# A sortedness test on the destination indices and a run-time fallback on GpSimd that takes the segment maximum edge by edge

A Trainium2 kernel in raw Bass, reviewed for correctness before it was run.

## The reference

~~~python
import numpy as np
import jax
import jax.numpy as jnp
def _softmax(x, axis=-1):
    return jax.nn.softmax(x, axis=axis)
def _gelu(x):
    return jax.nn.gelu(x, approximate=True)
def _silu(x):
    return jax.nn.silu(x)
def _sigmoid(x):
    return jax.nn.sigmoid(x)
def _layernorm(x, axis=-1, eps=1e-05):
    m = jnp.mean(x, axis=axis, keepdims=True)
    v = jnp.var(x, axis=axis, keepdims=True)
    return (x - m) / jnp.sqrt(v + eps)
def _scatter_add(tgt, idx, src, axis=0):
    return tgt.at[idx].add(src)
def _segment_sum(src, seg, n):
    return jax.ops.segment_sum(src, seg, n)
kernel_name = 'mk_gnn_preln_d1_gnn_r8_0cdbfd'
def setup_inputs(seed: int=0):
    np.random.seed(seed)
    _w = jnp.asarray
    def _rec_inputs():
        import jax
        import jax.numpy as jnp
        _gk = jax.random.key(seed)
        x = -0.0008691 + 1 * jax.random.normal(jax.random.fold_in(_gk, 1), (6250, 128), jnp.float32)
        _s = jax.random.randint(jax.random.fold_in(_gk, 2), (100000,), 0, 6250, jnp.int32)
        _d = jax.random.randint(jax.random.fold_in(_gk, 3), (100000,), 0, 6250, jnp.int32)
        _loop = jnp.arange(6250, dtype=jnp.int32)
        src = jnp.concatenate([_s, _d, _loop])
        dst = jnp.concatenate([_d, _s, _loop])
        _o = jnp.argsort(dst, stable=True)
        src = src[_o]
        dst = dst[_o]
        return (x, src, dst)
    x, src, dst = _rec_inputs()
    def _L0_gnn_setup():
        import jax, jax.numpy as jnp
        import numpy as np
        N_NODES = 1250
        N_EDGES = 80000
        IN_CH = 128
        OUT_CH = 128
        key = jax.random.key(seed)
        k1, k2, k3, k4 = jax.random.split(key, 4)
        x = jax.random.normal(k1, (N_NODES, IN_CH), dtype=jnp.float32)
        edge_index = jax.random.randint(k2, (2, N_EDGES), 0, N_NODES, dtype=jnp.int64)
        bound = 1.0 / np.sqrt(2 * IN_CH)
        W = jax.random.uniform(k3, (OUT_CH, 2 * IN_CH), dtype=jnp.float32, minval=-bound, maxval=bound)
        b = jax.random.uniform(k4, (OUT_CH,), dtype=jnp.float32, minval=-bound, maxval=bound)
        return {'x': x, 'W': W, 'b': b, 'edge_index': edge_index}
    _L0_gnn_all = _L0_gnn_setup()
    _L0_gnn_in = {k: v for k, v in _L0_gnn_all.items() if k in ('W', 'b')}
    del _L0_gnn_all
    return {'x': x, 'src': src, 'dst': dst, 'L0_gnn_W': _L0_gnn_in['W'], 'L0_gnn_b': _L0_gnn_in['b']}
def reference(x, src, dst, L0_gnn_W, L0_gnn_b):
    import jax
    import jax.numpy as jnp
    def _L0_gnn_ref(x, W, b, edge_index):
        import jax, jax.numpy as jnp
        import numpy as np
        N_NODES = 1250
        N_EDGES = 80000
        IN_CH = 128
        OUT_CH = 128
        src, dst = (edge_index[0], edge_index[1])
        x_i = x[dst]
        x_j = x[src]
        feat = jnp.concatenate([x_i, x_j - x_i], axis=-1)
        msg = feat @ W.T + b
        out = jax.ops.segment_max(msg, dst, num_segments=x.shape[0])
        return jnp.where(jnp.isfinite(out), out, 0.0)
    edge_index = jnp.stack([src, dst])
    h = jnp.maximum(_layernorm(x, axis=-1), 0.0)
    x = x + _L0_gnn_ref(h, L0_gnn_W, L0_gnn_b, edge_index)
    return x
_drawn_inputs = setup_inputs
def setup_inputs(seed=0):
    import zlib
    import numpy as np
    out = dict(_drawn_inputs(seed))
    spreads = {}
    factors = {}
    for name, (base, spread) in spreads.items():
        noise = np.random.default_rng([zlib.crc32(name.encode()), seed]).standard_normal(out[name].shape)
        drawn = base * np.exp(spread * noise) if base else spread * noise
        out[name] = jnp.asarray(drawn.astype(out[name].dtype))
    for name, factor in factors.items():
        out[name] = (out[name] * factor).astype(out[name].dtype)
    return out
~~~

## The kernel before

This version passed the check below.

~~~python
from contextlib import ExitStack
import concourse.bass as bass
from concourse import mybir
P = 128
F32 = mybir.dt.float32
BF16 = mybir.dt.bfloat16
I32 = mybir.dt.int32
ALU = mybir.AluOpType
ACT = mybir.ActivationFunctionType
AX = mybir.AxisListType
EPS = 1e-5
LOW = -3.0e38
GROUP = 8
STEPS = 12
SLOTS = 4
def edgeconv(nc, x, src, dst, W, b, out):
    nodes, D = x.shape
    edges = src.shape[0]
    tiles = -(-nodes // P)
    sizes = [4] + [GROUP] * ((tiles - 4 - 5) // GROUP)
    sizes += [tiles - sum(sizes) - 2, 2] if tiles - sum(sizes) > 2 else [tiles - sum(sizes)]
    spans = [(sum(sizes[:g]), sum(sizes[:g + 1])) for g in range(len(sizes))]
    groups = len(spans)
    full = nodes // P
    rest = nodes - full * P
    cols = -(-edges // P)
    turns = cols // (STEPS * SLOTS)
    FULL_TURN = [STEPS] * SLOTS
    left = cols - turns * STEPS * SLOTS
    LAST_TURN = [min(STEPS, left - i) for i in range(0, left, STEPS)]
    blocks_all = turns * SLOTS + len(LAST_TURN)
    steps_all = cols + blocks_all
    last_half = (blocks_all - 1) % 2
    tail = edges - (P - 1) * cols
    assert D == P and max(sizes) <= GROUP and 0 < tail <= cols and rest and tiles == full + 1
    assert turns > 2 and 0 < len(LAST_TURN) < SLOTS
    near = nc.dram_tensor("near_table", (tiles * P, D), F32, kind="Internal").ap()
    running = nc.dram_tensor("running_max", (P * cols + 1, D), F32, kind="Internal").ap()
    zero_row = P * cols
    running_by_part = running[0:P * cols, :].rearrange("(p t) d -> p t d", p=P)
    x_tiles = x[0:full * P, :].rearrange("(j p) d -> p j d", p=P)
    out_tiles = out[0:full * P, :].rearrange("(j p) d -> p j d", p=P)
    near_tiles = near.rearrange("(j p) d -> p j d", p=P)
    with ExitStack() as ctx:
        def sb(name, shape, dt):
            return ctx.enter_context(nc.sbuf_tensor(name, shape, dt))
        def sem(name):
            return ctx.enter_context(nc.semaphore(name))
        xs = sb("xs", [P, tiles, D], F32)
        hT = sb("hT", [P, tiles * P], F32)
        dense = sb("dense", [P, tiles, D], F32)
        xn = sb("xn", [P, 2, GROUP, D], F32)
        stats = sb("stats", [P, 2, GROUP, 6], F32)
        mv = sb("mv", [P, tiles, 2], F32)
        std = sb("std", [P, tiles], F32)
        rstd = sb("rstd", [P, tiles], F32)
        shift = sb("shift", [P, tiles], F32)
        w_sb = sb("w_sb", [P, 2 * D], F32)
        w_diff = sb("w_diff", [P, D], F32)
        wT = sb("wT", [P, 2, D], F32)
        bias = sb("bias", [P, D], F32)
        eps = sb("eps", [P, 1], F32)
        iota_i = sb("iota_i", [P, P], I32)
        part_i = sb("part_i", [P, 1], I32)
        iota_f = sb("iota_f", [P, P], F32)
        part_f = sb("part_f", [P, 1], F32)
        ident = sb("ident", [P, P], F32)
        step_down = sb("step_down", [P, P], F32)
        ones = sb("ones", [P, P], F32)
        last_row = sb("last_row", [P, P], F32)
        zero_f = sb("zero_f", [1, D], F32)
        zeros_b = sb("zeros_b", [P, P], BF16)
        src_sb = sb("src_sb", [P, cols], I32)
        dst_sb = sb("dst_sb", [P, cols], I32)
        dst_f = sb("dst_f", [P, cols], F32)
        fresh = sb("fresh", [P, cols], F32)
        lo_i = sb("lo_i", [P, cols], I32)
        lo = sb("lo", [P, cols], BF16)
        hi = sb("hi", [P, cols], BF16)
        before_i = sb("before_i", [P, 2], I32)
        before = sb("before", [P, 1], F32)
        run = sb("run", [P, 1], F32)
        linked = sb("linked", [P, 1], F32)
        linked_low = sb("linked_low", [P, 1], F32)
        whole = sb("whole", [P, 1], F32)
        whole_diag = sb("whole_diag", [P, P], F32)
        whole_low = sb("whole_low", [P, P], F32)
        mend_f = sb("mend_f", [P, 1], F32)
        mend_idx = sb("mend_idx", [P, 1], I32)
        idx = sb("idx", [P, SLOTS, STEPS], I32)
        rows = sb("rows", [P, max(tiles, SLOTS * STEPS), D], F32)
        fresh_blk = sb("fresh_blk", [P, 2, STEPS], F32)
        maxima = sb("maxima", [P, 2, STEPS, D], F32)
        le = sb("le", [P, 2, STEPS, P], BF16)
        eq = sb("eq", [P, 2, STEPS, tiles], BF16)
        counts = sb("counts", [P, tiles], F32)
        ends = sb("ends", [P, tiles], F32)
        upto = sb("upto", [P, tiles], F32)
        has_edges = sb("has_edges", [P, tiles], F32)
        last_f = sb("last_f", [P, tiles], F32)
        last_edge = sb("last_edge", [P, tiles], I32)
        tails_T = sb("tails_T", [P, P], F32)
        carried_T = sb("carried_T", [P, P + 1], F32)
        mend = sb("mend", [P, D], F32)
        mended = sb("mended", [P, D], F32)
        ps = ctx.enter_context(nc.psum_tensor("ps", [P, 8 * 512], F32))
        t_ps = [ps[:, i * 1024:(i + 1) * 1024] for i in range(2)]
        m_ps = [ps[:, 2048 + i * 1024:2048 + (i + 1) * 1024] for i in range(2)]
        def run_ps(h, t):
            at = (h * STEPS + t) * D
            return ps[:, at:at + D]
        iota_ps = ps[:, 6 * 512:6 * 512 + P]
        count_ps = ps[:, 7 * 512:7 * 512 + tiles]
        totals_ps = ps[:, 0:tiles]
        degree_ps = ps[:, 512:512 + tiles]
        tailT_ps = ps[:, 1024:1024 + P]
        carry_ps = ps[:, 1536:1536 + P]
        whole_ps = ps[:, 7 * 512 + 128:7 * 512 + 256]
        x_pad_set = sem("x_pad_set")
        edge_pad_set = sem("edge_pad_set")
        x_in = [sem(f"x_in{g}") for g in range(groups)]
        w_in = sem("w_in")
        bias_in = sem("bias_in")
        src_in = sem("src_in")
        dst_in = sem("dst_in")
        iota_set = sem("iota_set")
        dve_step = sem("dve_step")
        eps_set = sem("eps_set")
        ident_set = sem("ident_set")
        w_ready = sem("w_ready")
        wT_made = sem("wT_made")
        wT_ready = sem("wT_ready")
        var_ready = sem("var_ready")
        std_ready = sem("std_ready")
        rstd_ready = sem("rstd_ready")
        xn_pool = sem("xn_pool")
        xn_act = sem("xn_act")
        xn_dve = sem("xn_dve")
        xT_made = sem("xT_made")
        hT_ready = sem("hT_ready")
        near_made = sem("near_made")
        near_ready = sem("near_ready")
        near_out = sem("near_out")
        self_made = sem("self_made")
        self_ready = sem("self_ready")
        idx_in = [sem(f"idx_in{s}") for s in range(SLOTS)]
        block_begun = sem("block_begun")
        gathered = [sem(f"gathered{s}") for s in range(SLOTS)]
        chain = sem("chain")
        evacuated = sem("evacuated")
        maxima_out = [sem(f"maxima_out{h}") for h in range(2)]
        flags_ready = sem("flags_ready")
        counted = sem("counted")
        count_open = sem("count_open")
        count_done = sem("count_done")
        counts_ready = sem("counts_ready")
        totals_made = sem("totals_made")
        last_ready = sem("last_ready")
        mend_idx_ready = sem("mend_idx_ready")
        whole_ready = sem("whole_ready")
        whole_made = sem("whole_made")
        tailT_made = sem("tailT_made")
        carried_ready = sem("carried_ready")
        carry_made = sem("carry_made")
        mend_in = sem("mend_in")
        mended_ready = sem("mended_ready")
        mended_out = sem("mended_out")
        zero_set = sem("zero_set")
        zero_out = sem("zero_out")
        final_in = [sem(f"final_in{g}") for g in range(groups)]
        final_ready = sem("final_ready")
        out_done = sem("out_done")
        block = ctx.enter_context(nc.Block())
        CH = STEPS + 1
        def shares(g):
            a, z = spans[g]
            p = a + (z - a) // 4
            v = p + max(1, (z - a) // 3)
            return range(a, p), range(p, v), range(v, z)
        @block.sync
        def _(sp):
            sp.dma_start(xs[:, 0:spans[0][1], :], x_tiles[:, 0:spans[0][1], :]).then_inc(x_in[0], 16)
            for g in range(1, groups):
                a, z = spans[g]
                z = min(full, z)
                sp.dma_start(xs[:, a:z, :], x_tiles[:, a:z, :]).then_inc(x_in[g], 16)
            sp.wait_ge(x_pad_set, 1)
            sp.dma_start(xs[0:rest, full, :], x[full * P:nodes, :]).then_inc(x_in[groups - 1], 16)
            sp.wait_ge(edge_pad_set, 3)
            by_part = (P - 1) * cols
            sp.dma_start(src_sb[0:P - 1, :], src[0:by_part].rearrange("(p t) -> p t", t=cols)).then_inc(src_in, 16)
            sp.dma_start(src_sb[P - 1:P, 0:tail], src[by_part:edges][None, :]).then_inc(src_in, 16)
            sp.dma_start(dst_sb[0:P - 1, :], dst[0:by_part].rearrange("(p t) -> p t", t=cols)).then_inc(dst_in, 16)
            sp.dma_start(dst_sb[P - 1:P, 0:tail], dst[by_part:edges][None, :]).then_inc(dst_in, 16)
            sp.dma_start(before_i[1:P, :], bass.AP(dst.tensor, dst.offset + cols - 1,
                                                   [[cols, P - 1], [1, 2]])).then_inc(dst_in, 16)
            def indices(blk, s, n):
                sp.dma_start(idx[:, s, 0:n], src_sb[:, bass.ds(blk * STEPS, n)]).then_inc(idx_in[s], 16)
            def blocks(k, sizes, following):
                for s, n in enumerate(sizes):
                    blk = k * SLOTS + s
                    if s < len(following):
                        sp.wait_ge(chain, blk * CH + n + 1)
                        indices(blk + SLOTS, s, following[s])
                    sp.wait_ge(evacuated, blk + 1)
                    sp.dma_start(running_by_part[:, bass.ds(blk * STEPS, n), :],
                                 maxima[:, s % 2, 0:n, :]).then_inc(maxima_out[s % 2], 16)
            for g, (a, z) in enumerate(spans):
                if g == groups // 2:
                    sp.wait_ge(src_in, 32)
                    for s in range(SLOTS):
                        indices(s, s, STEPS)
                sp.wait_ge(near_ready, g + 1)
                sp.dma_start(near_tiles[:, a:z, :], dense[:, a:z, :]).then_inc(near_out, 16)
            sp.wait_ge(zero_set, 1)
            sp.dma_start(running[zero_row:zero_row + 1, :], zero_f[:, :]).then_inc(zero_out, 16)
            with sp.Fori(0, turns - 1) as k:
                blocks(k, FULL_TURN, FULL_TURN)
            blocks(turns - 1, FULL_TURN, LAST_TURN)
            blocks(turns, LAST_TURN, [])
            for g, (a, z) in enumerate(spans):
                sp.wait_ge(final_ready, g + 1)
                z = min(full, z)
                sp.dma_start(out_tiles[:, a:z, :], rows[:, a:z, :]).then_inc(out_done, 16)
            sp.dma_start(out[full * P:nodes, :], rows[0:rest, full, :]).then_inc(out_done, 16)
            sp.wait_ge(out_done, 16 * (groups + 1))
        @block.scalar
        def _(act):
            act.dma_start(w_sb[:, :], W).then_inc(w_in, 16)
            act.dma_start(bias[:, :], b[None, :].to_broadcast([P, D])).then_inc(bias_in, 16)
            act.wait_ge(wT_made, 1)
            nc.scalar.copy(wT[:, :, :].rearrange("p a d -> p (a d)"), t_ps[0][:, 0:2 * D]).then_inc(wT_ready, 1)
            def deviations(g):
                act.wait_ge(var_ready, g + 1)
                if g == 0:
                    act.wait_ge(eps_set, 1)
                at = slice(*spans[g])
                nc.scalar.activation(std[:, at], mv[:, at, 1], ACT.Sqrt, bias=eps[:, 0:1]).then_inc(std_ready, 1)
            def normalise(g):
                act.wait_ge(rstd_ready, g + 1)
                if g >= 2:
                    act.wait_ge(xT_made, g - 1)
                for j in shares(g)[2]:
                    last = nc.scalar.activation(xn[:, g % 2, j - spans[g][0], :], xs[:, j, :], ACT.Identity,
                                                bias=shift[:, j:j + 1], scale=rstd[:, j:j + 1])
                last.then_inc(xn_act, 1)
            def relu(g):
                a, z = spans[g]
                act.wait_ge(xT_made, g + 1)
                nc.scalar.activation(hT[:, a * P:z * P], t_ps[g % 2][:, 0:(z - a) * P], ACT.Relu).then_inc(hT_ready, 1)
            def near_copy(g):
                a, z = spans[g]
                act.wait_ge(near_made, g + 1)
                nc.scalar.copy(dense[:, a:z, :].rearrange("p j d -> p (j d)"),
                               m_ps[g % 2][:, 0:(z - a) * D]).then_inc(near_ready, 1)
            for g in range(groups + 2):
                if g < groups:
                    deviations(g)
                if 1 <= g <= groups:
                    relu(g - 1)
                if g < groups:
                    normalise(g)
                if g >= 2:
                    near_copy(g - 2)
            def blocks(k, first, sizes):
                for s, n in enumerate(sizes):
                    blk = k * SLOTS + s
                    h = s % 2
                    if not (first and s < 2):
                        act.wait_ge(maxima_out[h], (k * (SLOTS // 2) + s // 2) * 16)
                    act.wait_ge(chain, blk * CH + n + 1)
                    half = ps[:, h * STEPS * D:(h * STEPS + n) * D]
                    nc.scalar.copy(maxima[:, h, 0:n, :].rearrange("p t d -> p (t d)"), half).then_inc(evacuated, 1)
            blocks(0, True, FULL_TURN)
            with act.Fori(1, turns) as k:
                blocks(k, False, FULL_TURN)
            blocks(turns, False, LAST_TURN)
        @block.gpsimd
        def _(pool):
            nc.gpsimd.memset(xs[:, full, :], 0.0).then_inc(x_pad_set, 1)
            nc.gpsimd.memset(dst_sb[:, tail:cols], 64 * P - 1).then_inc(edge_pad_set, 1)
            nc.gpsimd.memset(src_sb[:, tail:cols], 0).then_inc(edge_pad_set, 1)
            nc.gpsimd.memset(before_i[:, :], -1).then_inc(edge_pad_set, 1)
            nc.gpsimd.iota(iota_i[:, :], [[1, P]], base=0, channel_multiplier=0).then_inc(iota_set, 1)
            nc.gpsimd.iota(part_i[:, :], [[0, 1]], base=0, channel_multiplier=1).then_inc(iota_set, 1)
            for g in range(groups):
                if len(shares(g)[0]):
                    pool.wait_ge(rstd_ready, g + 1)
                    if g >= 2:
                        pool.wait_ge(xT_made, g - 1)
                    for j in shares(g)[0]:
                        last = nc.gpsimd.tensor_scalar(xn[:, g % 2, j - spans[g][0], :], xs[:, j, :], mv[:, j, 0:1],
                                                       rstd[:, j:j + 1], ALU.subtract, ALU.mult)
                    last.then_inc(xn_pool, 1)
            pool.wait_ge(near_out, 16 * groups)
            def blocks(k, sizes):
                for s, n in enumerate(sizes):
                    pool.wait_ge(idx_in[s], k * 16 + 16)
                    pool.sem_inc(block_begun, 1)
                    for t in range(n):
                        nc.gpsimd.indirect_dma_start(
                            rows[:, s * STEPS + t, :], None, near[:, :],
                            bass.IndirectOffsetOnAxis(idx[:, s, t:t + 1], 0)).then_inc(gathered[s], 16)
            with pool.Fori(0, turns) as k:
                blocks(k, FULL_TURN)
            blocks(turns, LAST_TURN)
            pool.wait_ge(mend_idx_ready, 1)
            for h in range(2):
                pool.wait_ge(maxima_out[h], (blocks_all + 1 - h) // 2 * 16)
            nc.gpsimd.indirect_dma_start(mend[:, :], None, running[:, :],
                                         bass.IndirectOffsetOnAxis(mend_idx[:, 0:1], 0)).then_inc(mend_in, 16)
            pool.wait_ge(mended_ready, 1)
            nc.gpsimd.indirect_dma_start(running[:, :], bass.IndirectOffsetOnAxis(mend_idx[:, 0:1], 0),
                                         mended[:, :], None).then_inc(mended_out, 16)
            pool.wait_ge(last_ready, 1)
            pool.wait_ge(chain, steps_all)
            pool.wait_ge(mended_out, 16)
            pool.wait_ge(zero_out, 16)
            for g, (a, z) in enumerate(spans):
                for j in range(a, z):
                    nc.gpsimd.indirect_dma_start(
                        rows[:, j, :], None, running[:, :],
                        bass.IndirectOffsetOnAxis(last_edge[:, j:j + 1], 0)).then_inc(final_in[g], 16)
        @block.tensor
        def _(pe):
            pe.wait_ge(ident_set, 1)
            pe.wait_ge(w_ready, 1)
            nc.tensor.transpose(t_ps[0][:, 0:D], w_sb[:, D:2 * D], ident[:, :])
            nc.tensor.transpose(t_ps[0][:, D:2 * D], w_diff[:, :], ident[:, :]).then_inc(wT_made, 1)
            def transposes(g):
                a, z = spans[g]
                if len(shares(g)[0]):
                    pe.wait_ge(xn_pool, sum(len(shares(i)[0]) > 0 for i in range(g + 1)))
                pe.wait_ge(xn_dve, g + 1)
                pe.wait_ge(xn_act, g + 1)
                if g == 0:
                    pe.wait_ge(wT_ready, 1)
                if g >= 2:
                    pe.wait_ge(hT_ready, g - 1)
                for i in range(z - a):
                    last = nc.tensor.transpose(t_ps[g % 2][:, i * D:(i + 1) * D], xn[:, g % 2, i, :], ident[:, :])
                last.then_inc(xT_made, 1)
            def products(g, which, made, turn):
                a, z = spans[g]
                for j in range(a, z):
                    last = nc.tensor.matmul(m_ps[turn % 2][:, (j - a) * D:(j - a + 1) * D], hT[:, j * P:(j + 1) * P],
                                            wT[:, which, :], start=True, stop=True)
                last.then_inc(made, 1)
            def near_products(g):
                pe.wait_ge(hT_ready, g + 1)
                if g >= 2:
                    pe.wait_ge(near_ready, g - 1)
                products(g, 0, near_made, g)
            transposes(0)
            for g in range(1, groups):
                transposes(g)
                near_products(g - 1)
            near_products(groups - 1)
            for g in range(groups):
                turn = groups + g
                if g < 2:
                    pe.wait_ge(near_ready, turn - 1)
                else:
                    pe.wait_ge(self_ready, g - 1)
                products(g, 1, self_made, turn)
            pe.wait_ge(self_ready, groups)
            nc.tensor.matmul(count_ps, zeros_b[:, :], zeros_b[:, 0:tiles], start=True, stop=False,
                             skip_group_check=True).then_inc(count_open, 1)
            def blocks(k, sizes):
                for s, n in enumerate(sizes):
                    pe.wait_ge(flags_ready, k * SLOTS + (s + 1))
                    for t in range(n):
                        last = nc.tensor.matmul(count_ps, le[:, s % 2, t, :], eq[:, s % 2, t, :], start=False,
                                                stop=False, skip_group_check=True)
                    last.then_inc(counted, 1)
            pe.wait_ge(count_open, 1)
            with pe.Fori(0, turns) as k:
                blocks(k, FULL_TURN)
            blocks(turns, LAST_TURN)
            pe.wait_ge(counted, blocks_all)
            nc.tensor.matmul(count_ps, zeros_b[:, :], zeros_b[:, 0:tiles], start=False, stop=True,
                             skip_group_check=True).then_inc(count_done, 1)
            pe.wait_ge(evacuated, blocks_all)
            nc.tensor.transpose(tailT_ps, maxima[:, last_half, LAST_TURN[-1] - 1, :], ident[:, :]).then_inc(tailT_made, 1)
            pe.wait_ge(whole_ready, 1)
            nc.tensor.matmul(whole_ps, ones[:, :], whole_diag[:, :], start=True, stop=True).then_inc(whole_made, 1)
            pe.wait_ge(counts_ready, 1)
            nc.tensor.matmul(totals_ps, last_row[:, :], counts[:, :], start=True, stop=True)
            nc.tensor.matmul(degree_ps, step_down[:, :], counts[:, :], start=True, stop=True).then_inc(totals_made, 1)
            pe.wait_ge(carried_ready, 1)
            nc.tensor.transpose(carry_ps, carried_T[:, 0:P], ident[:, :]).then_inc(carry_made, 1)
        @block.vector
        def _(dve):
            own = [0]
            def then(ins):
                own[0] += 1
                ins.then_inc(dve_step, 1)
            def settled():
                dve.wait_ge(dve_step, own[0])
            nc.vector.memset(eps[:, :], EPS).then_inc(eps_set, 1)
            nc.vector.memset(zero_f[:, :], 0.0).then_inc(zero_set, 1)
            then(nc.vector.memset(ones[:, :], 1.0))
            dve.wait_ge(iota_set, 2)
            then(nc.vector.tensor_copy(iota_f[:, :], iota_i[:, :]))
            then(nc.vector.tensor_copy(part_f[:, :], part_i[:, :]))
            settled()
            then(nc.vector.tensor_scalar(ident[:, :], iota_f[:, :], part_f[:, 0:1], None, ALU.is_equal))
            settled()
            nc.vector.memset(zeros_b[:, :], 0.0).then_inc(ident_set, 1)
            dve.wait_ge(w_in, 16)
            nc.vector.tensor_tensor(w_diff[:, :], w_sb[:, 0:D], w_sb[:, D:2 * D], ALU.subtract).then_inc(w_ready, 1)
            def statistics(g):
                a, z = spans[g]
                dve.wait_ge(x_in[g], 32 if g == groups - 1 else 16)
                for j in range(a, z):
                    then(nc.vector.bn_stats(stats[:, g % 2, j - a, :], xs[:, j, :]))
                settled()
                for j in range(a, z):
                    last = nc.vector.bn_aggr(mv[:, j, :], stats[:, g % 2, j - a, :])
                last.then_inc(var_ready, 1)
            def normalise(g):
                at = slice(*spans[g])
                dve.wait_ge(std_ready, g + 1)
                then(nc.vector.reciprocal(rstd[:, at], std[:, at]))
                settled()
                nc.vector.scalar_tensor_tensor(shift[:, at], mv[:, at, 0], -1.0, rstd[:, at],
                                               ALU.mult, ALU.mult).then_inc(rstd_ready, 1)
                if g >= 2:
                    dve.wait_ge(xT_made, g - 1)
                for j in shares(g)[1]:
                    last = nc.vector.tensor_scalar(xn[:, g % 2, j - spans[g][0], :], xs[:, j, :], mv[:, j, 0:1],
                                                   rstd[:, j:j + 1], ALU.subtract, ALU.mult)
                last.then_inc(xn_dve, 1)
            statistics(0)
            for g in range(groups):
                if g + 1 < groups:
                    statistics(g + 1)
                normalise(g)
            dve.wait_ge(bias_in, 16)
            dve.wait_ge(near_out, 16 * groups)
            for g, (a, z) in enumerate(spans):
                dve.wait_ge(self_made, g + 1)
                nc.vector.tensor_tensor(dense[:, a:z, :],
                                        m_ps[(groups + g) % 2][:, 0:(z - a) * D].rearrange("p (j d) -> p j d", d=D),
                                        bias[:, None, :].to_broadcast([P, z - a, D]), ALU.add).then_inc(self_ready, 1)
            dve.wait_ge(dst_in, 48)
            then(nc.vector.tensor_copy(dst_f[:, :], dst_sb[:, :]))
            settled()
            then(nc.vector.tensor_tensor(fresh[:, 1:cols], dst_f[:, 1:cols], dst_f[:, 0:cols - 1], ALU.not_equal))
            then(nc.vector.memset(fresh[:, 0:1], 1.0))
            settled()
            then(nc.vector.tensor_scalar(fresh[:, :], fresh[:, :], LOW, None, ALU.mult))
            then(nc.vector.tensor_scalar(lo_i[:, :], dst_sb[:, :], P - 1, None, ALU.bitwise_and))
            settled()
            then(nc.vector.tensor_copy(lo[:, :], lo_i[:, :]))
            settled()
            then(nc.vector.tensor_scalar(lo_i[:, :], dst_sb[:, :], P.bit_length() - 1, None, ALU.logical_shift_right))
            settled()
            then(nc.vector.tensor_copy(hi[:, :], lo_i[:, :]))
            dve.wait_ge(self_ready, groups)
            then(nc.vector.tensor_copy(iota_ps, iota_f[:, :]))
            then(nc.vector.memset(run_ps(1, STEPS - 1), LOW))
            settled()
            def blocks(k, first, sizes):
                for s, n in enumerate(sizes):
                    blk = k * SLOTS + s
                    h = s % 2
                    base = blk * CH
                    if not (first and s < 2):
                        dve.wait_ge(counted, blk - 1)
                    at = bass.ds(blk * STEPS, n)
                    nc.vector.tensor_tensor(le[:, h, 0:n, :], iota_ps[:, None, :].to_broadcast([P, n, P]),
                                            lo[:, at, None].to_broadcast([P, n, P]), ALU.is_ge)
                    nc.vector.tensor_tensor(eq[:, h, 0:n, :], iota_ps[:, None, 0:tiles].to_broadcast([P, n, tiles]),
                                            hi[:, at, None].to_broadcast([P, n, tiles]),
                                            ALU.is_equal).then_inc(flags_ready, 1)
                    if not (first and s == 0):
                        dve.wait_ge(chain, base)
                    nc.vector.tensor_scalar(fresh_blk[:, h, 0:n], fresh[:, bass.ds(blk * STEPS, n)], 0.0, None,
                                            ALU.add).then_inc(chain, 1)
                    if not (first and s == 0):
                        dve.wait_ge(evacuated, blk)
                    dve.wait_ge(gathered[s], k * (16 * STEPS) + 16 * n)
                    for t in range(n):
                        before_ps = run_ps(h, t - 1) if t else run_ps(1 - h, STEPS - 1)
                        dve.wait_ge(chain, base + (t + 1))
                        nc.vector.scalar_tensor_tensor(run_ps(h, t), before_ps, fresh_blk[:, h, t:t + 1],
                                                       rows[:, s * STEPS + t, :], ALU.add, ALU.max).then_inc(chain, 1)
            then(nc.vector.tensor_copy(before[:, :], before_i[:, 0:1]))
            then(nc.vector.tensor_scalar(lo_i[:, :], dst_f[:, :], dst_f[:, 0:1], None, ALU.is_equal))
            settled()
            then(nc.vector.reduce_sum(run[:, :], lo_i[:, :], AX.X))
            then(nc.vector.tensor_tensor(linked[:, :], before[:, :], dst_f[:, 0:1], ALU.is_equal))
            settled()
            then(nc.vector.tensor_scalar(linked_low[:, :], linked[:, :], 1.0, -LOW, ALU.subtract, ALU.mult))
            then(nc.vector.scalar_tensor_tensor(whole[:, :], run[:, :], float(cols), linked[:, :], ALU.is_equal, ALU.mult))
            then(nc.vector.tensor_scalar(mend_f[:, :], part_f[:, :], float(cols), -1.0, ALU.mult, ALU.add))
            settled()
            nc.vector.tensor_scalar(whole_diag[:, :], ident[:, :], whole[:, 0:1], None, ALU.mult).then_inc(whole_ready, 1)
            nc.vector.tensor_tensor(mend_idx[:, :], mend_f[:, :], run[:, :], ALU.add).then_inc(mend_idx_ready, 1)
            then(nc.vector.tensor_scalar(step_down[:, :], iota_f[:, :], part_f[:, 0:1], 1.0, ALU.subtract, ALU.is_equal))
            then(nc.vector.tensor_scalar(whole_low[:, 0:1], part_f[:, :], float(P - 1), None, ALU.is_equal))
            settled()
            then(nc.vector.tensor_tensor(step_down[:, :], ident[:, :], step_down[:, :], ALU.subtract))
            then(nc.vector.tensor_scalar(last_row[:, :], ones[:, :], whole_low[:, 0:1], None, ALU.mult))
            settled()
            blocks(0, True, FULL_TURN)
            with dve.Fori(1, turns) as k:
                blocks(k, False, FULL_TURN)
            blocks(turns, False, LAST_TURN)
            dve.wait_ge(whole_made, 1)
            then(nc.vector.tensor_scalar(whole_low[:, :], whole_ps, 1.0, -LOW, ALU.subtract, ALU.mult))
            dve.wait_ge(tailT_made, 1)
            then(nc.vector.tensor_copy(tails_T[:, :], tailT_ps))
            then(nc.vector.memset(carried_T[:, 0:1], 0.0))
            settled()
            nc.vector.tensor_tensor_scan(carried_T[:, 1:P + 1], whole_low[:, :], tails_T[:, :], LOW,
                                         ALU.add, ALU.max).then_inc(carried_ready, 1)
            dve.wait_ge(count_done, 1)
            nc.vector.tensor_copy(counts[:, :], count_ps).then_inc(counts_ready, 1)
            dve.wait_ge(mend_in, 16)
            dve.wait_ge(carry_made, 1)
            nc.vector.scalar_tensor_tensor(mended[:, :], carry_ps, linked_low[:, 0:1], mend[:, :],
                                           ALU.add, ALU.max).then_inc(mended_ready, 1)
            dve.wait_ge(totals_made, 1)
            then(nc.vector.tensor_copy(ends[:, :], totals_ps))
            then(nc.vector.tensor_scalar(has_edges[:, :], degree_ps, 0.0, None, ALU.is_gt))
            settled()
            then(nc.vector.tensor_tensor_scan(upto[:, :], ones[:, 0:tiles], ends[:, :], 0.0, ALU.mult, ALU.add))
            settled()
            then(nc.vector.tensor_tensor(upto[:, :], upto[:, :], ends[:, :], ALU.subtract))
            settled()
            then(nc.vector.tensor_tensor(upto[:, :], upto[:, :], counts[:, :], ALU.add))
            settled()
            then(nc.vector.tensor_scalar(last_f[:, :], upto[:, :], float(-1 - zero_row), None, ALU.add))
            settled()
            then(nc.vector.tensor_tensor(last_f[:, :], last_f[:, :], has_edges[:, :], ALU.mult))
            settled()
            nc.vector.tensor_scalar(last_edge[:, :], last_f[:, :], float(zero_row), None, ALU.add).then_inc(last_ready, 1)
            then(nc.vector.tensor_tensor(dense[:, :, :], dense[:, :, :],
                                         has_edges[:, :, None].to_broadcast([P, tiles, D]), ALU.mult))
            settled()
            then(nc.vector.tensor_tensor(dense[:, :, :], dense[:, :, :], xs[:, :, :], ALU.add))
            settled()
            for g, (a, z) in enumerate(spans):
                dve.wait_ge(final_in[g], 16 * (z - a))
                nc.vector.tensor_tensor(rows[:, a:z, :], rows[:, a:z, :], dense[:, a:z, :],
                                        ALU.add).then_inc(final_ready, 1)
def kernel(**inputs):
    import numpy as np
    import concourse.bacc as bacc
    from concourse.bass_utils import run_bass_kernel_spmd as run
    nc = bacc.Bacc("TRN2", target_bir_lowering=False, num_devices=1)
    arrays, args = {}, []
    for name in ["x", "src", "dst", "L0_gnn_W", "L0_gnn_b"]:
        a = np.ascontiguousarray(inputs[name])
        arrays[f"in_{name}"] = a
        args.append(nc.dram_tensor(f"in_{name}", a.shape, mybir.dt.from_np(a.dtype), kind="ExternalInput").ap())
    args.append(nc.dram_tensor("out_x", inputs["x"].shape, F32, kind="ExternalOutput").ap())
    edgeconv(nc, *args)
    return run(nc, [arrays], core_ids=[0]).results[0]["out_x"]
~~~

## The change

The fast path takes the segment maximum as a running maximum along edges sorted by destination. This version also counts the places where a destination is smaller than the one before it, within a partition and across the partition seam. It sums the counts over partitions with a matmul of ones and hands the total to GpSimd as an integer. If the total is above zero, GpSimd rebuilds the maxima one edge at a time from a transposed near table, writes them to the running table and points `last_edge` at them; sorted input skips all of this.

~~~diff
--- before.py
+++ after.py
@@ -86,8 +86,11 @@
         whole_diag = sb("whole_diag", [P, P], F32)
         whole_low = sb("whole_low", [P, P], F32)
         mend_f = sb("mend_f", [P, 1], F32)
         mend_idx = sb("mend_idx", [P, 1], I32)
+        drops = sb("drops", [P, 1], F32)
+        drop = sb("drop", [P, 1], F32)
+        disorder = sb("disorder", [P, 1], I32)
         idx = sb("idx", [P, SLOTS, STEPS], I32)
         rows = sb("rows", [P, max(tiles, SLOTS * STEPS), D], F32)
         fresh_blk = sb("fresh_blk", [P, 2, STEPS], F32)
         maxima = sb("maxima", [P, 2, STEPS, D], F32)
@@ -114,8 +117,9 @@
         totals_ps = ps[:, 0:tiles]
         degree_ps = ps[:, 512:512 + tiles]
         tailT_ps = ps[:, 1024:1024 + P]
         carry_ps = ps[:, 1536:1536 + P]
+        drops_ps = ps[:, 7 * 512 + 256:7 * 512 + 257]
         whole_ps = ps[:, 7 * 512 + 128:7 * 512 + 256]
         x_pad_set = sem("x_pad_set")
         edge_pad_set = sem("edge_pad_set")
         x_in = [sem(f"x_in{g}") for g in range(groups)]
@@ -164,8 +168,14 @@
         carry_made = sem("carry_made")
         mend_in = sem("mend_in")
         mended_ready = sem("mended_ready")
         mended_out = sem("mended_out")
+        drops_ready = sem("drops_ready")
+        drops_made = sem("drops_made")
+        disorder_ready = sem("disorder_ready")
+        turned_in = sem("turned_in")
+        edges_in = sem("edges_in")
+        turned_out = sem("turned_out")
         zero_set = sem("zero_set")
         zero_out = sem("zero_out")
         final_in = [sem(f"final_in{g}") for g in range(groups)]
         final_ready = sem("final_ready")
@@ -274,8 +284,55 @@
             blocks(0, True, FULL_TURN)
             with act.Fori(1, turns) as k:
                 blocks(k, False, FULL_TURN)
             blocks(turns, False, LAST_TURN)
+        def edge_by_edge(pool):
+            HALF = P // 2
+            CHUNK = GROUP * D
+            near_T = hT
+            best_T = rows[:, 0:tiles, :].rearrange("p j d -> p (j d)")
+            edge_src = xn[0:1, 0, :, :].rearrange("p i d -> p (i d)").bitcast(I32)
+            edge_dst = xn[0:1, 1, :, :].rearrange("p i d -> p (i d)").bitcast(I32)
+            of_src, of_dst, larger = (mended[:, i:i + 1] for i in range(3))
+            nc.gpsimd.memset(best_T, LOW)
+            with pool.Fori(0, 2 * tiles) as i:
+                with nc.allow_non_contiguous_dma(reason="a transpose that only unsorted edges need"):
+                    nc.gpsimd.dma_start(near_T[:, bass.ds(i * HALF, HALF)],
+                                        near[bass.ds(i * HALF, HALF), :].rearrange("n d -> d n")).then_inc(turned_in, 16)
+                pool.wait_ge(turned_in, i * 16 + 16)
+                pool.sem_inc(block_begun, 1)
+            def chunk(at, n, so_far):
+                nc.gpsimd.dma_start(edge_src[:, 0:n], src[bass.ds(at, n)][None, :]).then_inc(edges_in, 16)
+                nc.gpsimd.dma_start(edge_dst[:, 0:n], dst[bass.ds(at, n)][None, :]).then_inc(edges_in, 16)
+                pool.wait_ge(edges_in, so_far)
+                pool.sem_inc(block_begun, 1)
+                with pool.Fori(0, n) as e:
+                    s = pool.value_load(edge_src[:, bass.ds(e, 1)], min_val=0, max_val=nodes - 1)
+                    d = pool.value_load(edge_dst[:, bass.ds(e, 1)], min_val=0, max_val=nodes - 1)
+                    pool.drain()
+                    nc.gpsimd.tensor_copy(of_src, near_T[:, bass.ds(s, 1)])
+                    nc.gpsimd.tensor_copy(of_dst, best_T[:, bass.ds(d, 1)])
+                    pool.drain()
+                    nc.gpsimd.tensor_scalar(larger, of_dst, of_src, None, ALU.max)
+                    pool.drain()
+                    nc.gpsimd.tensor_copy(best_T[:, bass.ds(d, 1)], larger)
+            with pool.Fori(0, edges // CHUNK) as c:
+                chunk(c * CHUNK, CHUNK, c * 32 + 32)
+            if edges % CHUNK:
+                chunk(edges // CHUNK * CHUNK, edges % CHUNK, (edges // CHUNK + 1) * 32)
+            pool.drain()
+            nc.gpsimd.tensor_scalar(near_T[:, :], best_T, LOW / 2, None, ALU.is_gt)
+            pool.drain()
+            nc.gpsimd.tensor_tensor(best_T, best_T, near_T[:, :], ALU.mult)
+            pool.drain()
+            with pool.Fori(0, 2 * tiles) as i:
+                with nc.allow_non_contiguous_dma(reason="a transpose that only unsorted edges need"):
+                    nc.gpsimd.dma_start(running[bass.ds(i * HALF, HALF), :].rearrange("n d -> d n"),
+                                        best_T[:, bass.ds(i * HALF, HALF)]).then_inc(turned_out, 16)
+                pool.wait_ge(turned_out, i * 16 + 16)
+                pool.sem_inc(block_begun, 1)
+            nc.gpsimd.iota(last_edge[:, :], [[P, tiles]], base=0, channel_multiplier=1)
+            pool.drain()
         @block.gpsimd
         def _(pool):
             nc.gpsimd.memset(xs[:, full, :], 0.0).then_inc(x_pad_set, 1)
             nc.gpsimd.memset(dst_sb[:, tail:cols], 64 * P - 1).then_inc(edge_pad_set, 1)
@@ -315,8 +372,11 @@
             pool.wait_ge(last_ready, 1)
             pool.wait_ge(chain, steps_all)
             pool.wait_ge(mended_out, 16)
             pool.wait_ge(zero_out, 16)
+            pool.wait_ge(disorder_ready, 1)
+            with pool.If(pool.value_load(disorder[0:1, 0:1], min_val=0, max_val=edges) > 0):
+                edge_by_edge(pool)
             for g, (a, z) in enumerate(spans):
                 for j in range(a, z):
                     nc.gpsimd.indirect_dma_start(
                         rows[:, j, :], None, running[:, :],
@@ -383,8 +443,10 @@
             pe.wait_ge(evacuated, blocks_all)
             nc.tensor.transpose(tailT_ps, maxima[:, last_half, LAST_TURN[-1] - 1, :], ident[:, :]).then_inc(tailT_made, 1)
             pe.wait_ge(whole_ready, 1)
             nc.tensor.matmul(whole_ps, ones[:, :], whole_diag[:, :], start=True, stop=True).then_inc(whole_made, 1)
+            pe.wait_ge(drops_ready, 1)
+            nc.tensor.matmul(drops_ps, ones[:, :], drops[:, :], start=True, stop=True).then_inc(drops_made, 1)
             pe.wait_ge(counts_ready, 1)
             nc.tensor.matmul(totals_ps, last_row[:, :], counts[:, :], start=True, stop=True)
             nc.tensor.matmul(degree_ps, step_down[:, :], counts[:, :], start=True, stop=True).then_inc(totals_made, 1)
             pe.wait_ge(carried_ready, 1)
@@ -497,8 +559,14 @@
             then(nc.vector.tensor_scalar(mend_f[:, :], part_f[:, :], float(cols), -1.0, ALU.mult, ALU.add))
             settled()
             nc.vector.tensor_scalar(whole_diag[:, :], ident[:, :], whole[:, 0:1], None, ALU.mult).then_inc(whole_ready, 1)
             nc.vector.tensor_tensor(mend_idx[:, :], mend_f[:, :], run[:, :], ALU.add).then_inc(mend_idx_ready, 1)
+            then(nc.vector.tensor_tensor(lo_i[:, 1:cols], dst_f[:, 1:cols], dst_f[:, 0:cols - 1], ALU.is_lt))
+            then(nc.vector.tensor_tensor(drop[:, :], dst_f[:, 0:1], before[:, :], ALU.is_lt))
+            settled()
+            then(nc.vector.reduce_sum(drops[:, :], lo_i[:, 1:cols], AX.X))
+            settled()
+            nc.vector.tensor_tensor(drops[:, :], drops[:, :], drop[:, :], ALU.add).then_inc(drops_ready, 1)
             then(nc.vector.tensor_scalar(step_down[:, :], iota_f[:, :], part_f[:, 0:1], 1.0, ALU.subtract, ALU.is_equal))
             then(nc.vector.tensor_scalar(whole_low[:, 0:1], part_f[:, :], float(P - 1), None, ALU.is_equal))
             settled()
             then(nc.vector.tensor_tensor(step_down[:, :], ident[:, :], step_down[:, :], ALU.subtract))
@@ -515,8 +583,10 @@
             then(nc.vector.memset(carried_T[:, 0:1], 0.0))
             settled()
             nc.vector.tensor_tensor_scan(carried_T[:, 1:P + 1], whole_low[:, :], tails_T[:, :], LOW,
                                          ALU.add, ALU.max).then_inc(carried_ready, 1)
+            dve.wait_ge(drops_made, 1)
+            nc.vector.tensor_copy(disorder[:, :], drops_ps).then_inc(disorder_ready, 1)
             dve.wait_ge(count_done, 1)
             nc.vector.tensor_copy(counts[:, :], count_ps).then_inc(counts_ready, 1)
             dve.wait_ge(mend_in, 16)
             dve.wait_ge(carry_made, 1)
~~~

## The check

The check is the build for the chip, then a run in the instruction-level simulator with its race detector on. The run must end, and the outputs must be finite and agree with the reference within bounds. The ways it can end:

A. it passes
B. a data race: two accesses to the same memory (SBUF, PSUM or DRAM) that nothing orders, a PSUM bank conflict among them
C. a semaphore race: a wait that different increments can meet, or an increment or clear that is not ordered with a wait and can change what the wait sees
D. deadlock or hang: instructions wait on each other for ever, whether the build finds the cycle, the simulator stops, or the run times out
E. NaN or inf turns up in an output or on the way
F. wrong values: finite, but they differ from the reference by more than the check allows
G. a read of memory that was never written or still holds another tile's data, or an access out of bounds
H. the build refuses the kernel: no space, an operand or instruction that the hardware rules do not allow, or a check of the builder such as low-precision accumulation
I. the chip stops the program with an error

## The review, before the run

Sizes: 6250 nodes give tiles = 49 and groups of 4, 8, 8, 8, 8, 8, 3, 2. 206250 edges give cols = 1612, turns = 33, LAST_TURN = [12, 12, 4], blocks_all = 135 and tail = 1526.

**Branch taken or not.** The input is sorted by dst. The padding of partition 127 is 8191, above every node, and `before_i` of partition 0 is -1. Both `is_lt` comparisons therefore give 0, `disorder` is 0, and the `pool.If` body is built but not run. It must still be legal:
- SWDGE takes 128 × 64 single-element runs per transposing DMA.
- Slices end at 98 × 64 = 6272 and 201 × 1024 + 426 = 206250.
- The semaphore target reaches 6464, close to what `gathered` already reaches.
- GpSimd touches no PSUM there.

The remaining build risk is `value_load` at a register offset and the Fori loops nested in an If.

**New Vector code.** `lo_i` is reused only after the `run` reduction has passed `settled()`. `drops` is reduced, settled, then added in place. `drop` is settled before it is read. Safe.

**Semaphores.** `drops_ready`, `drops_made` and `disorder_ready` each get one increment and one wait of 1. PE raises `drops_made` before it waits on `counts_ready`. Vector waits on `drops_made` before it raises `counts_ready`. There is no cycle. GpSimd waits on `disorder_ready` before `value_load`.

**SBUF.** Three [P, 1] tiles are added to roughly 180 KiB per partition. This fits.

**PSUM bank 7.** This bank now holds `count_ps` (columns 0–48), `whole_ps` (128–255) and `drops_ps` (256).
- The count group is closed by its `stop=True` matmul before the other two, so clearing written bits with `start=True` loses no sum.
- The copy of `count_ps` follows Vector's wait on `drops_made`, so that read is ordered after the new matmul.
- The read of `whole_ps` is not ordered against it.

PE now issues these back to back:

`nc.tensor.matmul(whole_ps, ...).then_inc(whole_made, 1)`
`pe.wait_ge(drops_ready, 1)`
`nc.tensor.matmul(drops_ps, ...).then_inc(drops_made, 1)`

`drops_ready` was raised before the first block, so that wait holds nothing back. Vector has finished its last chain step, because PE itself waited for `evacuated` to reach 135. Vector therefore sits at `dve.wait_ge(whole_made, 1)`. When `whole_made` fires, Vector reads 128 columns of `whole_ps` in bank 7 while PE writes `drops_ps` in bank 7, on all 128 partitions.

No semaphore runs from that read to the drops matmul. Vector's wait on `drops_made` comes only after `whole_low`, the tail copy and the scan. The columns differ, but the Trainium skill's PSUM page says that a TensorE write and a VectorE access collide by bank and quadrant, even on disjoint columns.

By the VectorE page's formula the Vector read lasts about 250 ns, and the one-column matmul follows the first matmul at once. Overlap is likely in time as well as allowed by the ordering.

The earlier version had no such pair. After `whole_made`, PE waited on `counts_ready`, which Vector raises after its last read of bank 7, and the next products went to banks 0 and 1. The rest of the kernel also keeps engines apart by bank: `iota_ps` is in 6 and `count_ps` in 7, and the block loop waits for `evacuated` before it even reads the other half. Moving `drops_ps` to an idle bank such as 4, or waiting on `drops_made` before reading `whole_ps`, would close the gap.

**Numerics on the sorted path.** These are unchanged; `last_edge` is still the DVE result.

Least trusted place: the `drops_ps` matmul against the read of `whole_ps`.

Chances: A 21, B 62, C 3, D 2, E 1, F 1, G 1, H 8, I 1.

Forecast: B.

## The result

The version failed with a data race.

~~~text
PsumBankConflict: PSUM bank conflict (core 0): DVE READ(ps) and the earlier PE WRITE(ps) both use PSUM bank 7, partitions 0-31, and nothing orders them: the earlier instruction is PE instruction #1766 and engine DVE is only synchronized with PE instructions through #1765. Two engines may not access one 2048-byte PSUM bank within the same 32-partition quadrant at the same time, reads included and whether or not their bytes overlap (here partitions 0-127 on PE and 0-127 on DVE): the bank is one single-ported RAM per partition and the hardware does not arbitrate. On trn2 the NEFF runs to completion and NRT reports TRAINIUM_NC_ERROR_TYPE_PSUM_COLLISION (NRT_EXEC_COMPLETED_WITH_ERR, code 1004), a colliding read can return corrupted data and a colliding Activation or DVE write is mostly dropped; measured for every pairing of a PE write, an Activation read or write and a DVE read or write in one block, clean across quadrants and across banks. Order the two with a semaphore wait, or put them on different banks. (neuron-cc's scheduler fences such pairs, in a pass concourse does not run; Tile serializes the accesses to each PSUM bank.)
Prior Instruction I-1347 :  PE Matmult wait:S[drops_ready]>=1 out=[dt.float32@ps_set+3840:[[4096, 128], [1, 1]]] in=[dt.float32@drops_set:[[1, 128], [1, 1]], dt.float32@ones_set:[[128, 128], [1, 128]]] start_tensor_calc=True stop_tensor_calc=True tile_size=(128, 128) tile_position=(0, 0)  update:S[drops_made]++1
Current Instruction I-2087 : DVE TensorScalarPtr wait:S[whole_made]>=1 out=[dt.float32@whole_low_set:[[128, 128], [1, 128]]] in=[dt.float32@ps_set+3712:[[4096, 128], [1, 128]], 1, 300000000000000000000000000000000000000] op0=AluOpType.subtract reverse0=False op1=AluOpType.mult reverse1=False apply_transpose=False is_tensor_scalar_addr=False is_scalar_tensor_tensor=False is_tensor_tensor_scan=False negate_second_output=False  update:S[dve_step]++1
~~~

## The repair

A later version passed the same check. Against the failing version:

~~~diff
--- before.py
+++ after.py
@@ -118,7 +118,7 @@
         degree_ps = ps[:, 512:512 + tiles]
         tailT_ps = ps[:, 1024:1024 + P]
         carry_ps = ps[:, 1536:1536 + P]
-        drops_ps = ps[:, 7 * 512 + 256:7 * 512 + 257]
+        drops_ps = ps[:, 6 * 512 + P:6 * 512 + P + 1]
         whole_ps = ps[:, 7 * 512 + 128:7 * 512 + 256]
         x_pad_set = sem("x_pad_set")
         edge_pad_set = sem("edge_pad_set")
~~~

## Why

Two lines of the change cause the conflict. One places the new result:

`drops_ps = ps[:, 7 * 512 + 256:7 * 512 + 257]`

That is column 3840 of `ps`, in bank 7. `whole_ps` starts at 7 * 512 + 128 = 3712, in the same bank. The tool prints both offsets: `ps_set+3840` for PE and `ps_set+3712` for DVE.

The other is the place where the matmul is issued. On PE the order is the matmul into `whole_ps`, which raises `whole_made`, then `pe.wait_ge(drops_ready, 1)`, then the matmul into `drops_ps`.

That wait cannot hold PE back. In code order Vector raises `drops_ready` before `blocks(0, True, FULL_TURN)`. PE has already passed `pe.wait_ge(evacuated, blocks_all)`, so all 135 blocks are done.

When `whole_made` fires, Vector runs

`then(nc.vector.tensor_scalar(whole_low[:, :], whole_ps, 1.0, -LOW, ALU.subtract, ALU.mult))`

and PE is free to run the drops matmul. Vector's wait on `drops_made` comes later, after the tail copy and the scan. Before the drops matmul, PE waits for nothing that follows the read.

So DVE knows PE only through the `whole_ps` matmul, the one that raises `whole_made`. This fits the message: synchronised through #1765, in conflict with #1766. Both instructions cover partitions 0-127, so every quadrant is shared. The tool names partitions 0-31.

The version before had no such pair. After the `whole_ps` matmul, PE next waited on `counts_ready`, which Vector raises after its last read of bank 7.

The repair moves `drops_ps` to column 6 * 512 + 128, in bank 6, and changes nothing else. It cures the fault, because the read of `whole_ps` and the drops matmul no longer share a bank. No PE write to bank 7 follows the `whole_ps` matmul any more.

Bank 6 needs its own check, because `iota_ps` occupies columns 0-127 of it.
- Vector last reads `iota_ps` when it builds `le` and `eq` of the last block. PE waits for `flags_ready` of that block before counting it, and for `evacuated` of 135 after that, so those reads are finished.
- Vector's only later access to bank 6 is the copy to `disorder`, which follows its wait on `drops_made`.
- No later PE matmul goes to bank 6. `totals_ps`, `degree_ps` and `carry_ps` are in banks 0, 1 and 3.

The sortedness arithmetic, the three new SBUF tiles, `pool.If` and `edge_by_edge` have nothing to do with the message, and the repair leaves them alone. Waiting on `drops_made` before the read of `whole_ps` should also order the pair; not run.

The evidence does not settle whether `edge_by_edge` is correct. The check's input is sorted by `dst`, so by the code `disorder` is 0 and that body is built but not executed. How much of the two accesses would coincide in time is not shown either.

## On a chip

It can do harm on a chip. The Trainium skill's page "PSUM — Partial Sum Buffer" reports that a TensorE write and a VectorE read of one bank and quadrant raise `PSUM_COLLISION` even on disjoint columns, that the run ends with status 1004, and that the reader can get wrong data, here in `whole_low`. Whether this read and this one-column matmul would overlap in time on a device is not shown.

## The review in hindsight

The review was right and named the exact pair the tool reports. The deciding step was to ask what the new wait holds back: "`drops_ready` was raised before the first block, so that wait holds nothing back." It then placed Vector at its wait on `whole_made` and looked for an edge from the read to the drops matmul. It found that the wait on `drops_made` comes only afterwards.

It also judged the conflict by bank, not by column, and compared with the earlier version, where `counts_ready` stood between the read and PE's next matmul.

Of its two remedies, moving `drops_ps` to another bank is the kind the repair took, with bank 6 in place of the suggested bank 4. Its remark that overlap in time is likely was an estimate. The tool's objection rests on the shared bank and the missing order, not on timing.

## What to carry to other kernels

When a new matmul result is packed into free columns of a PSUM bank, list every other engine's access to that bank and find the semaphore that orders each one against the new write. Disjoint columns do not help, because the conflict is by bank and 32-partition quadrant. A wait inserted between two matmuls protects a read only if its increment comes after that read has completed; one raised before the read does not protect it. Before moving the result to another bank, make the same list for that bank.
